# A change to a kernel

A Trainium2 kernel in raw Bass. Each change is traced through the code before it is run; then its result is given, and at the end why.

## The inputs

From the reference program:

~~~python
kernel_name = 'mk_audio_tower_d1_tok_audfeat256_r4_620835'
~~~

The reference program's inputs, by name, type and shape:

~~~text
x: float32 [128, 64, 750]
L0_tok_w: float32 [1, 64]
L0_tok_b: float32 [1]
L0_attn_Q: float32 [8, 32, 64]
L0_attn_K: float32 [8, 32, 64]
L0_attn_VO: float32 [8, 64, 64]
L0_ffn_hl_w: float32 [4, 16, 64]
L0_ffn_hl_b: float32 [4, 16]
L0_ffn_wq: float32 [4, 4, 16, 16]
L0_ffn_wk: float32 [4, 16, 16]
L0_ffn_wv: float32 [4, 16, 16]
L0_ffn_gate_w: float32 [4, 4, 64]
L0_ffn_gate_b: float32 [4, 4]
L0_ffn_ln_g: float32 [16]
L0_ffn_ln_b: float32 [16]
L0_ffn_fc1_w: float32 [16, 16]
L0_ffn_fc1_b: float32 [16]
L0_ffn_fc2_w: float32 [16, 16]
L0_ffn_fc2_b: float32 [16]
L0_ffn_fnorm_g: float32 [16]
L0_ffn_fnorm_b: float32 [16]
L0_ffn_fgate_w: float32 [4, 64]
~~~

## The kernel

This version passes the check below. Parts that the changes do not touch are left out, as marked.

~~~python
from contextlib import ExitStack
import concourse.bass as bass
from concourse import mybir
F32 = mybir.dt.float32
BF16 = mybir.dt.bfloat16
ALU = mybir.AluOpType
ACT = mybir.ActivationFunctionType
AX = mybir.AxisListType
NBATCH, NFEAT, NTIME = 128, 64, 750
KW = 8
NTOK = -(-NTIME // KW)
TP = 96
HEADS, RANK = 8, 32
NH, NE, HD = 4, 4, 16
QB = 32
WIDTH = [QB, 2 * QB, NTOK]
# ... lines 17 to 21 left out
def positive(v):
    return not isinstance(v, int) or v > 0
def exists(m, total):
    return not isinstance(m, int) or 0 <= m < total
def bcast(ap, axis, n):
    ap = ap.unsqueeze(axis)
    shape = list(ap.shape)
    shape[axis] = n
    return ap.broadcast_to(shape)
def audio_tower(nc, x, tok_w, tok_b, attn_q, attn_k, attn_vo, hl_w, hl_b, wq, wk, wv, gate_w, gate_b,
                ln_g, ln_b, fc1_w, fc1_b, fc2_w, fc2_b, fnorm_g, fnorm_b, fgate_w, out):
    with ExitStack() as ctx:
        def sb(name, shape, dt=F32):
            return ctx.enter_context(nc.sbuf_tensor(name, shape, dt))
        def sem(name):
            return ctx.enter_context(nc.semaphore(name))
        psum = ctx.enter_context(nc.psum_tensor("psum", [128, 8, 512], F32))
        ident_w = sb("ident_w", [128, 130])
        ident = ident_w[:, 0:128]
        neg_half = sb("neg_half", [TP, 16])
# ... lines 42 to 48 stand in the diff
        zeroed2 = sem("zeroed2")
        zeroed3 = sem("zeroed3")
        zeroed4 = sem("zeroed4")
        pool_own = sem("pool_own")
        consts_ready = sem("consts_ready")
        tok_loaded = sem("tok_loaded")
# ... lines 55 to 69 stand in the diff
        tok_maxed = sem("tok_maxed")
        tok_shifted = sem("tok_shifted")
# ... lines 72 to 79 left out
        h_pooled = sem("h_pooled")
        x_pairs = x.rearrange("(p two) f t -> p (two f) t", two=2)
# ... lines 82 to 104 stand in the diff
        ln_rstd = sem("ln_rstd")
        ln_done = sem("ln_done")
        at_turned = sem("at_turned")
        at_xT = sem("at_xT")
        at_projected = sem("at_projected")
        at_q = sem("at_q")
        at_scored = sem("at_scored")
        at_maxed = sem("at_maxed")
        at_shifted = sem("at_shifted")
        at_exped = sem("at_exped")
        at_summed = sem("at_summed")
        at_inverted = sem("at_inverted")
        at_normed = sem("at_normed")
        at_pturned = sem("at_pturned")
        at_pT = sem("at_pT")
        at_mixed = sem("at_mixed")
        at_cT = sem("at_cT")
        at_out = sem("at_out")
        at_added = sem("at_added")
# ... lines 124 to 138 stand in the diff
        wk_s = sb("wk_s", [HD, NH, HD])
        wvT = sb("wvT", [HD, NH, HD])
        m_s = sb("m_s", [HD, NH, NE, HD])
        aq = sb("aq", [NFEAT + 1, NE, NH, 32])
        wsx = sb("wsx", [NFEAT + 1, NH, 32])
        wtok = sb("wtok", [NFEAT + 1, 2, NH, HD])
# ... lines 145 to 149 left out
        b1 = sb("b1", [NFEAT, 1])
# ... lines 151 to 161 left out
        q3 = sb("q3", [128, 2, 4, NJ, NE, QB])
        va = sb("va", [TP, 2, 4, NH, 32])
        nz = sb("nz", [TP, 2, 4, NH, HD])
        resid = sb("resid", [TP, NH, HD])
# ... lines 166 to 175 stand in the diff
        gs = sb("gs", [TP, 2, 16])
        gr = sb("gr", [TP, 2, 16])
        yy = sb("yy", [TP, 2, 256])
        st = sb("st", [TP, 2, 2, 4, 16])
# ... lines 180 to 186 stand in the diff
        fo = sb("fo", [TP, 2, 256])
# ... lines 188 to 190 left out
        fm = sb("fm", [TP, 2, 4])
# ... lines 192 to 197 stand in the diff
            y_made y_sum y_cent y_sq y_var y_eps y_rstd y_mul y_gam fx_made r1_fxt r1_fxc r1_fc1 r1_hx h_masked r1_fc2 t_made z_made
            z_sum z_cent z_sq z_var z_eps z_rstd z_mul z_gam fo_made r1_fot r1_foc r1_fl fl_maxed fl_shifted fl_exped
            fl_summed fl_inv fl_w fo_mul ho_made causal_set"""
        S = {n: sem(n) for n in names3.split()}
# ... lines 202 to 208 left out
        F_ = psum[:, 0, :]
        def front_bank(g, e):
            return psum[:, (e + 1) % 4 if isinstance(g, int) and g == 0 else 0, 0:4 * TP]
        SJ = [psum[:, 2, NH * WIDTH[1]:NH * (WIDTH[1] + WIDTH[0])].rearrange("p (n u) -> p n u", n=NH),
              psum[:, 2, 0:NH * WIDTH[1]].rearrange("p (n u) -> p n u", n=NH),
              psum[:, 1, 0:NH * WIDTH[2]].rearrange("p (n u) -> p n u", n=NH)]
        CT = psum[:, 5, 0:NE * TP]
# ... lines 216 to 222 left out
        def _(sp):
# ... lines 224 to 267 left out
            for g2 in range(2):
                sp.wait_ge(out_done[g2], 16 * NQUAD // 2)
        @block.gpsimd
        def _(pool):
            pool.memset(ident_w[:, :], 0.0).then_inc(zeroed, 1)
            pool.memset(neg_half[:, :], -0.5).then_inc(zeroed, 1)
            pool.memset(xs[:, :, NTIME:NTOK * KW], 0.0).then_inc(zeroed, 1)
# ... lines 275 to 278 left out
            pool.affine_select(out=ident, in_=ident, compare_op=ALU.not_equal, fill=1.0,
# ... lines 280 to 286 stand in the diff
                pool.wait_ge(x_weighted_a, p + 1)
                pool.tensor_tensor(w[:, 0:4, :], w[:, 0:4, :], w[:, 4:8, :], ALU.add).then_inc(x_fold, 1)
            def tokens(q):
                for v in range(V1):
                    fold(q, v)
            tokens(0)
            with pool.Fori(1, NPAIR // V1) as q:
                tokens(q)
            def ln_power(g):
                pool.wait_ge(ln_var, g + 1)
# ... lines 297 to 315 stand in the diff
            cA = causA[:, :].rearrange("p (e t) -> p e t", e=NE)
            pool.affine_select(out=cA, in_=cA, compare_op=ALU.not_equal, fill=1.0, base=0,
                               pattern=[[0, NE], [-1, QB]], channel_multiplier=1).then_inc(causal_set, 1)
# ... lines 319 to 327 stand in the diff
            def guard(m, v, g):
                pool.wait_ge(c_normed, m + 1)
                pool.wait_ge(f_va, g + 1)
                o = o3[:, v // 4, v % 4, :, :, :]
                pool.tensor_tensor(o, o, bcast(nz[:, v // 4, v % 4, :, :], 2, NE), ALU.mult).then_inc(c_guarded, 1)
            def gates(g, g2):
                pool.wait_ge(g_inv, g + 1)
                e = ge[:, g2, :].rearrange("p (a e) -> p a e", e=NE)
                pool.tensor_tensor(e, e, bcast(gr[:, g2, :], 2, NE), ALU.mult).then_inc(g_gs, 1)
                pool.wait_ge(g_gs, g + 1)
                o = o3[:, g2, :, :, :, :].rearrange("p b n e d -> p (b n e) d")
                pool.tensor_tensor(o, o, bcast(ge[:, g2, :], 2, HD), ALU.mult).then_inc(g_mul, 1)
            def norm_square(g, g2, k, cent, sq):
                pool.wait_ge(cent, g + 1)
                pool.tensor_tensor(ysq[:, g2, k, :], yc[:, g2, k, :], yc[:, g2, k, :], ALU.mult).then_inc(sq, 1)
# ... lines 343 to 367 left out
            def experts(q):
                for v in range(V2):
# ... lines 370 to 396 left out
                    if v % 4 == 3 and exists(g + 2, NQUAD):
# ... lines 398 to 407 stand in the diff
            experts(3)
            with pool.Fori(4, NBATCH // V2 - 1) as q:
# ... lines 410 to 413 left out
        def _(pe):
            def turn(q, v):
# ... lines 416 to 420 left out
                for k in range(KW):
                    mm = pe.matmul(turned(v % 2)[:, k, 0:130], xs[:, v, k:NTOK * KW:KW], ident_w[:, :],
                                   start=True, stop=True)
                mm.then_inc(x_turned, 1)
# ... lines 425 to 430 left out
            with pe.Fori(1, NPAIR // V1) as q:
                tokens(q)
# ... lines 433 to 442 stand in the diff
                for e in range(NE):
                    c = HD * (NE * n + e)
                    mm = pe.matmul(psum[0:HD, 1, c:c + HD], wq_s[:, n, e, :], wk_s[:, n, :], start=True, stop=True)
            mm.then_inc(w_made, 1)
            pe.wait_ge(w_read, 1)
            for n in range(NH):
                pe.matmul(psum[0:NFEAT + 1, 1, 64 * n:64 * n + 64], whl[:, n, :], m_s[:, n, :, :].rearrange("p e d -> p (e d)"),
                          start=True, stop=True)
                pe.matmul(psum[0:NFEAT + 1, 2, HD * n:HD * n + HD], whl[:, n, :], wvT[:, n, :], start=True, stop=True)
                mm = pe.matmul(psum[0:NFEAT + 1, 2, 64 + HD * n:64 + HD * n + HD], whl[:, n, :], ident[0:HD, 0:HD],
                               start=True, stop=True)
# ... lines 454 to 538 stand in the diff
                    pe.wait_ge(f_qc, 4 * g)
                pe.wait_ge(ln3_done, g + 1)
                pe.transpose(F_[:, 0:TP], xn3[:, 0:2, :].rearrange("p b f -> p (b f)"), ident[0:TP, 0:TP])
                for b in range(1, 4):
                    mm = pe.transpose(F_[0:NFEAT, TP * b:TP * b + TP], xn3[:, b, :], ident[0:TP, 0:TP])
                mm.then_inc(f_turned, 1)
# ... lines 545 to 548 left out
            def front_tok(g, g2):
# ... lines 550 to 553 left out
                mm.then_inc(f_tok, 1)
# ... lines 555 to 640 left out
            def experts(q):
                for v in range(V2):
# ... lines 643 to 692 left out
                    if v % 4 == 1 and more:
                        front_tok(g + 1, f2)
                    rest(19)
                    if v % 4 == 2 and more:
                        front_q(g + 1, f2, 1)
                    if v % 4 == 3 and more:
# ... lines 699 to 714 stand in the diff
            experts(3)
            with pe.Fori(4, NBATCH // V2 - 1) as q:
# ... lines 717 to 720 left out
        def _(act):
# ... lines 722 to 725 left out
            def weigh(q, v):
# ... lines 727 to 735 left out
                ins.then_inc(x_weighted_a, 1)
            def store_h(q, v):
# ... lines 738 to 740 left out
                for b in range(2):
                    ins = act.activation(h[0:NTOK, bass.ds(2 * V1 * q + (2 * v + b), 1), :].rearrange("p o f -> p (o f)"),
                                         x_sum[0:NTOK, v, NFEAT * b:NFEAT * (b + 1)], ACT.Copy,
                                         scale=tok_r[0:NTOK, v, b:b + 1])
                ins.then_inc(h_pooled, 1)
            def tokens(q):
                for v in range(V1):
                    exp_tok(q, v)
                    weigh(q, v)
                    if exists(V1 * q + v - 2, NPAIR):
                        store_h(q if v > 1 else q - 1, (v - 2) % V1)
            tokens(0)
# ... lines 753 to 759 stand in the diff
            act.wait_ge(w_made, 2)
            act.activation(aq[:, :, :, 0:HD].rearrange("p e n d -> p n e d"),
                           psum[0:NFEAT + 1, 1, 0:256].rearrange("p (n e d) -> p n e d", n=NH, e=NE), ACT.Copy).then_inc(w_read, 1)
            act.activation(wtok[:, :, :, :].rearrange("p a n d -> p (a n d)"), psum[0:NFEAT + 1, 2, 0:128], ACT.Copy).then_inc(w_read, 1)
# ... lines 764 to 820 stand in the diff
            def front_diag(g, g2):
                act.wait_ge(f_sx, g + 1)
                for n in range(NH):
                    rows = slice(32 * n, 32 * n + 32)
                    ins = act.activation(sxd[rows, g2, :, n, :], F_[rows, 0:4 * TP].rearrange("p (b t) -> p b t", b=4)[:, :, 0:NTOK],
                                         ACT.Copy)
                ins.then_inc(f_diag, 1)
            def front_q(g, g2, e):
                act.wait_ge(f_q, 4 * g + e + 1)
                act.activation(q3[:, g2, :, :, e, :], front_bank(g, e).rearrange("p (b j t) -> p b j t", b=4, j=NJ),
                               ACT.Copy).then_inc(f_qc, 1)
            def exp3(m, v):
# ... lines 833 to 836 left out
                ins.then_inc(s_exped, 1)
# ... lines 838 to 846 left out
            def experts(q):
                for v in range(V2):
# ... lines 849 to 887 left out
                    if v % 4 == 1 and exists(G13, NQUAD):
                        g2 = (v - 13) // 4 % 2
                        act.wait_ge(r1_fc1, G13 + 1)
                        act.activation(hx[:, g2, :], R1[0:NFEAT, 0:4 * TP], ACT.Relu, bias=b1[:, :]).then_inc(r1_hx, 1)
# ... lines 892 to 897 left out
                    if v % 4 == 2 and more:
                        front_q(g + 1, f2, 1)
                    if v % 4 == 3 and more:
                        front_q(g + 1, f2, 3)
# ... lines 902 to 910 stand in the diff
            experts(0)
# ... lines 912 to 914 left out
            with act.Fori(4, NBATCH // V2 - 1) as q:
# ... lines 916 to 919 left out
        def _(dve):
            def shift_tok(q, v):
                p, v2 = V1 * q + v, v % 2
                dve.wait_ge(x_turned, p + 1)
                s = tok_s[0:NTOK, v2, :].rearrange("p (k b) -> p k b", b=2)
                dve.tensor_scalar(s, turned(v2)[:, :, 128:130], tokb[0:NTOK, :], None, ALU.add).then_inc(tok_scored, 1)
# ... lines 926 to 930 left out
            def weigh(q, v):
# ... lines 932 to 938 left out
                dve.tensor_tensor(xw[0:NTOK, v2, 0:KD, :].rearrange("p k (b f) -> p k b f", b=2),
                                  turned(v2)[:, 0:KD, 0:128].rearrange("p k (b f) -> p k b f", b=2),
                                  bcast(e.rearrange("p (k b) -> p k b", b=2)[:, 0:KD, :], 3, NFEAT), ALU.mult).then_inc(x_weighted, 1)
# ... lines 942 to 944 left out
                dve.reciprocal(tok_r[0:NTOK, v, :], tok_l[0:NTOK, v2, :]).then_inc(tok_inverted, 1)
            def sum_tok(q, v):
                p, v2 = V1 * q + v, v % 2
                dve.wait_ge(x_fold, p + 1)
                dve.tensor_reduce(x_sum[0:NTOK, v, :], xw[0:NTOK, v2, 0:4, :].rearrange("p k c -> p c k"), AX.X,
                                  ALU.add).then_inc(x_summed, 1)
            def tokens(q):
                for v in range(V1):
                    shift_tok(q, v)
# ... lines 954 to 962 stand in the diff
            dve.memset(aq[:, :, :, :], 0.0).then_inc(zeroed3, 1)
# ... lines 964 to 966 left out
            dve.memset(va[:, :, :, :, HD:32], 1.0).then_inc(zeroed4, 1)
# ... lines 968 to 970 left out
            tokens(0)
# ... lines 972 to 978 stand in the diff
                        ins = dve.bn_stats(ln_bn[:, b, :], h[:, bass.ds(4 * g + b, 1), :].rearrange("p o f -> p (o f)"))
# ... lines 980 to 1045 stand in the diff
                    ins = dve.bn_stats(l3_bn[:, b, :], h[:, bass.ds(4 * g + b, 1), :].rearrange("p o f -> p (o f)"))
                ins.then_inc(ln3_stat, 1)
                dve.wait_ge(ln3_stat, g + 1)
                dve.memset(spot[:, :], 0.0)
                for b in range(4):
                    ins = dve.bn_aggr(l3_mv[:, b, :], l3_bn[:, b, :])
                ins.then_inc(ln3_agg, 1)
                dve.wait_ge(ln3_agg, g + 1)
                dve.tensor_scalar(l3_ve[:, 0:4], l3_mv[:, 0:4, 1], EPS_LN, None, ALU.add).then_inc(ln3_var, 1)
# ... lines 1055 to 1156 left out
            def experts(q):
                for v in range(V2):
# ... lines 1159 to 1200 left out
                        norm3(m - 2, (v - 2) % V2, 2 * q + (v - 2) // 4)
                    if v % 4 == 3 and exists(g + 2, NQUAD):
# ... lines 1203 to 1215 stand in the diff
            experts(2)
            experts(3)
            with dve.Fori(4, NBATCH // V2 - 1) as q:
# ... lines 1219 to 1239 left out
~~~

## The check

Each version is built for the chip and then run in the instruction-level simulator with its race detector on. The run must end, and the outputs must be finite and agree with the reference within bounds. A version can fail by a data race, a semaphore race, a deadlock, NaN or inf, wrong values, a read of memory that it has not written, or a refusal by the build. The simulator fills memory that was never written with NaN and refuses most reads of bytes that still belong to an earlier tile.

## Change 1, to the kernel above

~~~diff
--- before.py
+++ after.py
@@ -42,7 +42,7 @@
         tokb = sb("tokb", [TP, 1])
         q_w = sb("q_w", [RANK, HEADS, NFEAT])
         k_w = sb("k_w", [RANK, HEADS, NFEAT])
-        g_w = sb("g_w", [128, HEADS * NFEAT])
+        g_w = sb("g_w", [128, 2, 128])
         vo_w = sb("vo_w", [128, HEADS // 2, NFEAT])
         h = sb("h", [TP, NBATCH, NFEAT])
         zeroed = sem("zeroed")
@@ -55,15 +55,12 @@
         attn_loaded = sem("attn_loaded")
         NPAIR = NBATCH // 2
         V1 = 4
-        xs = sb("xs", [128, V1, NTOK * KW])
         tok_s = sb("tok_s", [TP, 2, 2 * KW])
         tok_m = sb("tok_m", [TP, 2, 2])
         tok_d = sb("tok_d", [TP, 2, 2 * KW])
         tok_e = sb("tok_e", [TP, 2, 2 * KW])
         tok_l = sb("tok_l", [TP, 2, 2])
         tok_r = sb("tok_r", [TP, V1, 2])
-        xw = sb("xw", [TP, 2, KW, 128])
-        x_sum = sb("x_sum", [TP, V1, 128])
         x_loaded = [sem(f"x_loaded{i}") for i in range(V1)]
         x_turned = sem("x_turned")
         tok_scored = sem("tok_scored")
@@ -82,23 +79,27 @@
         def turned(v2):
             return psum[0:NTOK, 4 * v2:4 * v2 + 4, :].rearrange("p a (two c) -> p (a two) c", two=2)
         V2 = 8
+        V4 = 4
         NQUAD = NBATCH // 4
         HP = HEADS // 2
         NT = 3
+        TB = 32
         ln_bn = sb("ln_bn", [TP, 4, 6])
         ln_mv = sb("ln_mv", [TP, 4, 2])
         ln_ve = sb("ln_ve", [TP, 4])
         ln_rs = sb("ln_rs", [TP, 4])
         spot = sb("spot", [1, 1])
-        xn = sb("xn", [TP, 2, 4, 2, NFEAT])
-        xT = sb("xT", [128, 2, 4, 2, NTOK])
-        qs = sb("qs", [128, 2, 4, HP, TP])
-        mx = sb("mx", [128, 2, NT, 2])
-        pl = sb("pl", [128, 2, NT, 2])
-        pr = sb("pr", [128, 4, NT, 2])
-        pu = sb("pu", [128, 4, NT, 2, NTOK])
-        pT = sb("pT", [NTOK, 2, HP * TP])
-        cT = sb("cT", [128, 2, HP, TP])
+        xc = sb("xc", [TP, 4, NFEAT])
+        xn = sb("xn", [TP, V4, 4, 2, NFEAT])
+        xT = sb("xT", [128, 2, 4, TP])
+        kp = sb("kp", [128, 2, 4, HP, TP])
+        mx = sb("mx", [128, NT, 2, HP])
+        pl = sb("pl", [128, NT, 2, HP])
+        pr = sb("pr", [128, NT, 2, HP])
+        pu = sb("pu", [128, NT, 2, HP, NTOK])
+        pT = sb("pT", [NTOK, 2, 2, HP, NT, 4, TB])
+        cT = sb("cT", [128, 4, HP, TP])
+        ln_cent = sem("ln_cent")
         ln_stat = sem("ln_stat")
         ln_agg = sem("ln_agg")
         ln_var = sem("ln_var")
@@ -124,15 +125,18 @@
         g_made = sem("g_made")
         g_ready = sem("g_ready")
         at_Q = psum[:, 0, 0:4 * TP].rearrange("p (b t) -> p b t", b=4)
-        def at_S(v):
-            s = psum[:, 1 + 2 * (v % 2):3 + 2 * (v % 2), :].rearrange("p a (two c) -> p (a two) c", two=2)
-            return s[:, 0:NT, 0:2 * NTOK]
-        def at_proj(g, hp):
-            bank = hp if isinstance(g, int) and g == 0 else 0
-            return psum[:, bank, 0:4 * TP].rearrange("p (b t) -> p b t", b=4)[:, :, 0:NTOK]
-        at_P = psum[0:NTOK, 5, 0:NT * 128]
-        at_C = psum[:, 6, 0:HP * TP]
-        at_O = psum[0:TP, 7, 0:NFEAT]
+        def at_proj(half):
+            return psum[:, 7 * half, 0:4 * TP].rearrange("p (b t) -> p b t", b=4)
+        def at_bank(slot, par):
+            return psum[:, 1 + 2 * slot + par, 0:HP * NTOK]
+        def at_S(slot):
+            return psum[:, 1 + 2 * slot:3 + 2 * slot, 0:HP * NTOK].rearrange("p a (h u) -> p a h u", h=HP)
+        def at_P(ring):
+            return psum[0:NTOK, 5 + ring, :]
+        def at_C(ring):
+            return psum[:, 5 + ring, 0:HP * TP]
+        def at_O(half):
+            return psum[0:TP, 6, 0:2 * NFEAT]
         NJ = 3
         whl = sb("whl", [HD, NH, NFEAT + 1])
         wq_s = sb("wq_s", [HD, NH, NE, HD])
@@ -166,10 +170,7 @@
         mx3 = sb("mx3", [128, 2, NJ, NH])
         pu3 = sb("pu3", [128, 2, NH, NJ, NTOK])
         ct3 = sb("ct3", [128, NE, TP])
-        pT3 = sb("pT3", [NTOK, NH, NE, NJ, QB])
         r3 = sb("r3", [TP, 2, NH * NE])
-        o3 = sb("o3", [TP, 2, 4, NH, NE, HD])
-        oT = sb("oT", [128, 2, 4, TP])
         gl = sb("gl", [TP, 2, 64])
         ge = sb("ge", [TP, 2, 64])
         gm = sb("gm", [TP, 2, 16])
@@ -180,7 +181,6 @@
         yc = sb("yc", [TP, 2, 2, 256])
         ysq = sb("ysq", [TP, 2, 2, 256])
         fx = sb("fx", [TP, 2, 256])
-        fxT = sb("fxT", [NFEAT, 2, 4 * TP])
         hx = sb("hx", [NFEAT, 2, 4 * TP])
         hxm = sb("hxm", [NFEAT + 1, 2, 4 * TP])
         ft = sb("ft", [TP, 2, 256])
@@ -192,6 +192,14 @@
         fs = sb("fs", [TP, 2, 4])
         fr = sb("fr", [TP, 2, 4])
         ho = sb("ho", [TP, 2, 256])
+        with ExitStack() as early:
+            xs = early.enter_context(nc.sbuf_tensor("xs", [128, V1, NTOK * KW], F32))
+            xw = early.enter_context(nc.sbuf_tensor("xw", [TP, 2, KW, 128], F32))
+            x_sum = early.enter_context(nc.sbuf_tensor("x_sum", [TP, V1, 128], F32))
+        pT3 = sb("pT3", [NTOK, NH, NE, NJ, QB])
+        o3 = sb("o3", [TP, 2, 4, NH, NE, HD])
+        oT = sb("oT", [128, 2, 4, TP])
+        fxT = sb("fxT", [NFEAT, 2, 4 * TP])
         names3 = """ff_loaded w_made w_read ln3_stat ln3_agg ln3_var ln3_rstd ln3_done f_turned f_xT f_sx f_diag
             f_tok f_va f_q f_qc f_resid s_scored s_maxed s_shifted s_exped p_turned p_copied p_mixed c_copied c_turned c_inv c_normed
             c_guarded r0_turned r0_copied r0_gated g_added g_maxed g_shifted g_exped g_summed g_inv g_gs g_mul g_sum
@@ -280,7 +288,7 @@
                                base=0, pattern=[[-1, 128]], channel_multiplier=1).then_inc(pool_own, 1)
             pool.wait_ge(pool_own, 1)
             pool.memset(h[64:TP, :, :], 0.0).then_inc(zeroed2, 1)
-            pool.wait_ge(zeroed2, 4)
+            pool.wait_ge(zeroed2, 1)
             def fold(q, v):
                 p, w = V1 * q + v, xw[0:NTOK, v % 2, :, :]
                 pool.wait_ge(x_weighted, p + 1)
@@ -297,19 +305,36 @@
                 if positive(g):
                     pool.wait_ge(ln_done, g)
                 pool.tensor_tensor(ln_rs[:, 0:4], ln_ve[:, 0:4], neg_half[:, 0:4], ALU.pow).then_inc(ln_rstd, 1)
-            def norm_p(m, v):
-                pool.wait_ge(at_inverted, m + 1)
-                p = pu[:, v % 4, :, :, :].rearrange("p a b u -> p (a b) u")
-                pool.tensor_tensor(p, p, bcast(pr[:, v % 4, :, :].rearrange("p a b -> p (a b)"), 2, NTOK),
+            def ln_apply(g, r):
+                pool.wait_ge(ln_agg, g + 1)
+                pool.tensor_tensor(xc[:, :, :], h[:, bass.ds(4 * g, 4), :], bcast(ln_mv[:, :, 0], 2, NFEAT),
+                                   ALU.subtract).then_inc(ln_cent, 1)
+                pool.wait_ge(ln_cent, g + 1)
+                pool.wait_ge(ln_rstd, g + 1)
+                if positive(4 * (g - V4)):
+                    pool.wait_ge(at_mixed, 4 * (g - V4) + 4)
+                elif not isinstance(g, int) or g == V4:
+                    pool.wait_ge(at_mixed, 4)
+                for a in range(2):
+                    ins = pool.tensor_tensor(xn[:, r, :, a, :], xc[:, :, :], bcast(ln_rs[:, :], 2, NFEAT), ALU.mult)
+                ins.then_inc(ln_done, 1)
+            def norm_p(s, j):
+                pool.wait_ge(at_inverted, s + 1)
+                p = pu[:, j, :, :, :].rearrange("p a b u -> p (a b) u")
+                pool.tensor_tensor(p, p, bcast(pr[:, j, :, :].rearrange("p a b -> p (a b)"), 2, NTOK),
                                    ALU.mult).then_inc(at_normed, 1)
-            def attention(q):
-                for v in range(V2):
-                    m, g = V2 * q + v, 2 * q + v // 4
-                    if exists(m - 1, NBATCH):
-                        norm_p(m - 1, (v - 1) % V2)
-                    if v % 4 == 0 and exists(g + 1, NQUAD):
-                        ln_power(g + 1)
-            ln_power(0)
+            def attention(g, r):
+                for j in range(NT):
+                    s = NT * g + j
+                    if exists(s - 1, NT * NQUAD):
+                        norm_p(s - 1, (j - 1) % NT)
+                    if j == 1 and exists(g + 2, NQUAD):
+                        ln_power(g + 2)
+                    if j == 2 and exists(g + 2, NQUAD):
+                        ln_apply(g + 2, (r + 2) % V4)
+            for g in range(2):
+                ln_power(g)
+                ln_apply(g, g)
             pool.memset(causA[:, :], 0.0).then_inc(causal_set, 1)
             pool.memset(causB[:, :, :], 0.0).then_inc(causal_set, 1)
             pool.wait_ge(causal_set, 2)
@@ -319,9 +344,11 @@
             pool.affine_select(out=causB[:, :, :], in_=causB[:, :, :], compare_op=ALU.is_ge, fill=MASKED, base=0,
                                pattern=[[0, NH], [-1, QB]], channel_multiplier=1).then_inc(causal_set, 1)
             pool.wait_ge(causal_set, 4)
-            attention(0)
-            with pool.Fori(1, NBATCH // V2 - 1) as q:
-                attention(q)
+            for r in range(V4):
+                attention(r, r)
+            with pool.Fori(1, NQUAD // V4 - 1) as q:
+                for r in range(V4):
+                    attention(V4 * q + r, r)
             def power3(g):
                 pool.wait_ge(ln3_var, g + 1)
                 pool.tensor_tensor(l3_rs[:, 0:4], l3_ve[:, 0:4], neg_half[:, 0:4], ALU.pow).then_inc(ln3_rstd, 1)
@@ -398,10 +425,13 @@
                         power3(g + 2)
                     for s in (12, 18, 21, 8, 11, 17):
                         rest(s)
+            for r in range(V4 - 1):
+                attention(NQUAD - V4 + r, r)
             power3(0)
             power3(1)
-            attention(NBATCH // V2 - 1)
-            attention(NBATCH // V2)
+            attention(NQUAD - 1, V4 - 1)
+            attention(NQUAD, 0)
+            attention(NQUAD + 1, 1)
             experts(0)
             experts(1)
             experts(2)
@@ -433,10 +463,13 @@
             pe.wait_ge(x_weighted, NPAIR - 1)
             pe.wait_ge(x_weighted_a, NPAIR - 1)
             pe.wait_ge(attn_loaded, 16 * 4)
-            pe.wait_ge(zeroed2, 4)
-            for hd in range(HEADS):
-                mm = pe.matmul(psum[0:NFEAT, 0, NFEAT * hd:NFEAT * (hd + 1)], q_w[:, hd, :], k_w[:, hd, :],
-                               start=True, stop=True)
+            pe.wait_ge(zeroed2, 1)
+            for half in range(2):
+                for i in range(2):
+                    for par in range(2):
+                        hd = 2 * (2 * i + half) + par
+                        mm = pe.matmul(psum[64 * half:64 * half + 64, 0, 64 * (2 * i + par):64 * (2 * i + par) + 64],
+                                       k_w[:, hd, :], q_w[:, hd, :], start=True, stop=True)
             mm.then_inc(g_made, 1)
             pe.wait_ge(ff_loaded, FF_LOADS)
             for n in range(NH):
@@ -454,85 +487,126 @@
             mm.then_inc(w_made, 1)
             pe.wait_ge(w_read, 4)
             pe.wait_ge(g_ready, 1)
-            def turn_x(g, g2):
+            def turn_x(g, r):
                 pe.wait_ge(ln_done, g + 1)
                 if positive(4 * g):
                     pe.wait_ge(at_q, 4 * g)
                 for b in range(4):
-                    mm = pe.transpose(at_Q[:, b, :], xn[:, g2, b, :, :].rearrange("p a f -> p (a f)"), ident[0:TP, 0:TP])
+                    mm = pe.transpose(at_Q[:, b, :], xn[:, r, b, :, :].rearrange("p a f -> p (a f)"), ident[0:TP, 0:TP])
                 mm.then_inc(at_turned, 1)
-            def project(g, g2, hp):
-                if hp == 0:
+            def project(g, r, i):
+                if i == 0:
                     pe.wait_ge(at_xT, g + 1)
-                elif positive(g):
-                    pe.wait_ge(at_q, 4 * g + hp)
-                pe.matmul(at_proj(g, hp), g_w[:, 128 * hp:128 * (hp + 1)], xT[:, g2, :, 0, :],
-                          start=True, stop=True).then_inc(at_projected, 1)
-            def score(m, g, v):
-                b, g2 = v % 4, v // 4
+                else:
+                    pe.wait_ge(at_q, 4 * g + 2)
+                for half in range(2):
+                    rows = slice(64 * half, 64 * half + 64)
+                    mm = pe.matmul(at_proj(half), g_w[rows, i, :], xT[rows, r % 2, :, :], start=True, stop=True)
+                mm.then_inc(at_projected, 1)
+            def score_room(g, j):
+                s = NT * g + j
+                if j == 0:
+                    pe.wait_ge(at_q, 4 * g + 4)
+                if positive(s - 1):
+                    pe.wait_ge(at_shifted, s - 1)
+            def score(g, r, j):
+                for b in range(4):
+                    for par in range(2):
+                        rows = slice(64 * par, 64 * par + 64)
+                        mm = pe.matmul(at_bank((r + j) % 2, par)[TB * b:TB * b + TB, :],
+                                       xT[rows, r % 2, b, TB * j:TB * j + TB], kp[rows, r % 2, b, :, 0:NTOK],
+                                       start=True, stop=True)
+                mm.then_inc(at_scored, 1)
+            def turn_p(s, j, par, ring):
+                pe.wait_ge(at_normed, s + 1)
+                room = 2 * s + par - (0 if (j, par) in ((1, 1), (2, 0)) else 1)
+                if positive(room):
+                    pe.wait_ge(at_pT, room)
+                for hp in range(HP):
+                    mm = pe.transpose(at_P(ring)[:, 128 * hp:128 * hp + 128], pu[:, j, par, hp, :], ident)
+                mm.then_inc(at_pturned, 1)
+            def mix(g, r, b, ring):
                 if b == 0:
-                    pe.wait_ge(at_q, 4 * g + 4)
-                if positive(m - 1):
-                    pe.wait_ge(at_shifted, m - 1)
-                q = qs[:, g2, b, :, :].rearrange("p a t -> p (a t)")
-                for t in range(NT):
-                    mm = pe.matmul(at_S(v)[:, t, :], q[:, 128 * t:128 * (t + 1)],
-                                   xT[:, g2, b, :, :].rearrange("p a u -> p (a u)"), start=True, stop=True)
-                mm.then_inc(at_scored, 1)
-            def turn_p(m, v, par):
-                pe.wait_ge(at_normed, m + 1)
-                if positive(2 * m + par):
-                    pe.wait_ge(at_pT, 2 * m + par)
-                for t in range(NT):
-                    mm = pe.transpose(at_P[:, 128 * t:128 * (t + 1)], pu[:, v % 4, t, par, :], ident)
-                mm.then_inc(at_pturned, 1)
-            def mix(m, v, par):
-                pe.wait_ge(at_pT, 2 * m + par + 1)
-                if par == 0 and positive(m):
-                    pe.wait_ge(at_cT, m)
-                pe.matmul(at_C[64 * par:64 * par + 64, :], xn[0:NTOK, v // 4, v % 4, 0, :], pT[:, par, :],
-                          start=True, stop=True).then_inc(at_mixed, 1)
-            def give_out(m, v):
-                pe.wait_ge(at_cT, m + 1)
-                if positive(m):
-                    pe.wait_ge(at_added, m)
-                for hp in range(HP):
-                    mm = pe.matmul(at_O, cT[:, v % 2, hp, :], vo_w[:, hp, :], start=(hp == 0), stop=(hp == HP - 1))
+                    pe.wait_ge(at_pT, 2 * NT * g + 2 * NT)
+                elif b == 1 and exists(g + 1, NQUAD):
+                    pe.wait_ge(at_pT, 2 * NT * g + 2 * NT + 1)
+                elif b == 2:
+                    pe.wait_ge(at_cT, 4 * g + 2)
+                elif b == 3:
+                    pe.wait_ge(at_cT, 4 * g + 1)
+                    if exists(g + 1, NQUAD):
+                        pe.wait_ge(at_pT, 2 * NT * g + 2 * NT + 2)
+                for par in range(2):
+                    mm = pe.matmul(at_C(ring)[64 * par:64 * par + 64, :], xn[0:NTOK, r, b, 0, :],
+                                   pT[:, r % 2, par, :, :, b, :], start=True, stop=True)
+                mm.then_inc(at_mixed, 1)
+            def give_out(g, half):
+                pe.wait_ge(at_cT, 4 * g + 4)
+                if half == 1:
+                    pe.wait_ge(at_added, 2 * g + 1)
+                for b in (2 * half, 2 * half + 1):
+                    for hp in range(HP):
+                        mm = pe.matmul(at_O(half)[:, NFEAT * (b % 2):NFEAT * (b % 2) + NFEAT], cT[:, b, hp, :], vo_w[:, hp, :],
+                                       start=(hp == 0), stop=(hp == HP - 1))
                 mm.then_inc(at_out, 1)
-            def attention(q):
-                for v in range(V2):
-                    m, g, g2 = V2 * q + v, 2 * q + v // 4, (v // 4 + 1) % 2
-                    more = exists(g + 1, NQUAD)
-                    v2, v3 = (v - 2) % V2, (v - 3) % V2
-                    if exists(m - 2, NBATCH):
-                        turn_p(m - 2, v2, 0)
-                    if v % 4 == 3 and more:
-                        project(g + 1, g2, 1)
-                    if exists(m, NBATCH):
-                        score(m, g, v)
-                    if exists(m - 2, NBATCH):
-                        turn_p(m - 2, v2, 1)
-                    if v % 4 == 2 and more:
-                        turn_x(g + 1, g2)
-                    if v % 4 == 3 and more:
-                        project(g + 1, g2, 2)
-                    if exists(m - 3, NBATCH):
-                        give_out(m - 3, v3)
-                    if v % 4 == 2 and more:
-                        project(g + 1, g2, 0)
-                    if v % 4 == 3 and more:
-                        project(g + 1, g2, 3)
-                    if exists(m - 2, NBATCH):
-                        mix(m - 2, v2, 0)
-                        mix(m - 2, v2, 1)
+            def attention(g, r):
+                more, now, before, past = (exists(g + d, NQUAD) for d in (1, 0, -1, -2))
+                s, r1, b1 = NT * g, (r + 1) % V4, (r - 1) % V4
+                if now:
+                    score_room(g, 0)
+                if more:
+                    turn_x(g + 1, r1)
+                if now:
+                    score(g, r, 0)
+                if before:
+                    if past:
+                        pe.wait_ge(at_cT, 4 * (g - 2) + 3)
+                    turn_p(s - 2, 1, 0, 0)
+                if past:
+                    give_out(g - 2, 0)
+                if before:
+                    turn_p(s - 2, 1, 1, 0)
+                if now:
+                    score_room(g, 1)
+                if more:
+                    project(g + 1, r1, 0)
+                if now:
+                    score(g, r, 1)
+                if past:
+                    give_out(g - 2, 1)
+                if before:
+                    turn_p(s - 1, 2, 0, 0)
+                if more:
+                    project(g + 1, r1, 1)
+                if now:
+                    score_room(g, 2)
+                if before:
+                    if past:
+                        pe.wait_ge(at_added, 2 * (g - 2) + 2)
+                    turn_p(s - 1, 2, 1, 1)
+                if now:
+                    score(g, r, 2)
+                    turn_p(s, 0, 0, 0)
+                if before:
+                    mix(g - 1, b1, 0, 1)
+                    mix(g - 1, b1, 1, 0)
+                if now:
+                    if before:
+                        pe.wait_ge(at_cT, 4 * (g - 1) + 1)
+                    turn_p(s, 0, 1, 1)
+                if before:
+                    mix(g - 1, b1, 2, 0)
+                    mix(g - 1, b1, 3, 1)
             turn_x(0, 0)
-            for hp in range(HP):
-                project(0, 0, hp)
+            for i in range(2):
+                project(0, 0, i)
             pe.wait_ge(x_weighted, NPAIR)
             pe.wait_ge(x_weighted_a, NPAIR)
-            attention(0)
-            with pe.Fori(1, NBATCH // V2 - 1) as q:
-                attention(q)
+            for r in range(V4):
+                attention(r, r)
+            with pe.Fori(1, NQUAD // V4 - 1) as q:
+                for r in range(V4):
+                    attention(V4 * q + r, r)
             pe.wait_ge(causal_set, 4)
             def front_turn(g, g2):
                 if positive(g):
@@ -699,16 +773,18 @@
                         front_q(g + 1, f2, 3)
                     if exists(m - 1, NBATCH):
                         mix3(m - 1, (v - 1) % V2)
-            attention(NBATCH // V2 - 1)
+            for r in range(V4):
+                attention(NQUAD - V4 + r, r)
             pe.wait_ge(at_q, HP * NQUAD)
             front_turn(0, 0)
-            attention(NBATCH // V2)
+            attention(NQUAD, 0)
             front_sx(0, 0)
+            attention(NQUAD + 1, 1)
             front_tok(0, 0)
-            pe.wait_ge(at_shifted, NBATCH)
+            pe.wait_ge(at_shifted, NT * NQUAD)
             for e in range(NE):
                 front_q(0, 0, e)
-            pe.wait_ge(at_added, NBATCH)
+            pe.wait_ge(at_added, 2 * NQUAD)
             experts(0)
             experts(1)
             experts(2)
@@ -753,7 +829,8 @@
             with act.Fori(1, NPAIR // V1) as q:
                 tokens(q)
             act.wait_ge(g_made, 1)
-            act.activation(g_w[0:NFEAT, :], psum[0:NFEAT, 0, :], ACT.Copy, scale=float(NFEAT) ** -0.5).then_inc(g_ready, 1)
+            act.activation(g_w[:, :, :].rearrange("p i c -> p (i c)"), psum[:, 0, 0:256], ACT.Copy,
+                           scale=float(NFEAT) ** -0.5).then_inc(g_ready, 1)
             act.wait_ge(w_made, 1)
             act.activation(m_s[:, :, :, :].rearrange("p n e d -> p (n e d)"), psum[0:HD, 1, 0:256], ACT.Copy,
                            scale=float(HD) ** 0.5).then_inc(w_read, 1)
@@ -764,57 +841,69 @@
             act.activation(wsx[:, :, 0:HD], psum[0:NFEAT + 1, 2, 64:128].rearrange("p (n d) -> p n d", n=NH), ACT.Copy).then_inc(w_read, 1)
             store_h(NPAIR // V1 - 1, V1 - 2)
             store_h(NPAIR // V1 - 1, V1 - 1)
-            def copy_xT(g, g2):
+            def copy_xT(g, r):
                 act.wait_ge(at_turned, g + 1)
-                for par in range(2):
-                    rows = slice(64 * par, 64 * par + 64)
-                    ins = act.activation(xT[rows, g2, :, par, :], at_Q[rows, :, 0:NTOK], ACT.Copy)
-                ins.then_inc(at_xT, 1)
-            def copy_q(g, g2, hp):
-                act.wait_ge(at_projected, 4 * g + hp + 1)
-                act.activation(qs[:, g2, :, hp, 0:NTOK], at_proj(g, hp), ACT.Copy).then_inc(at_q, 1)
-            def exp_s(m, v):
-                act.wait_ge(at_shifted, m + 1)
-                p = pu[:, v % 4, :, :, :].rearrange("p a b u -> p (a b u)")
+                act.activation(xT[:, r % 2, :, :].rearrange("p b t -> p (b t)"),
+                               at_Q.rearrange("p b t -> p (b t)"), ACT.Copy).then_inc(at_xT, 1)
+            def copy_k(g, r, i):
+                act.wait_ge(at_projected, 2 * g + i + 1)
+                for half in range(2):
+                    act.activation(kp[:, r % 2, :, 2 * i + half, :], at_proj(half), ACT.Copy).then_inc(at_q, 1)
+            def exp_s(s, j):
+                act.wait_ge(at_shifted, s + 1)
+                p = pu[:, j, :, :, :].rearrange("p a b u -> p (a b u)")
                 act.activation(p, p, ACT.Exp).then_inc(at_exped, 1)
-            def copy_pT(m, par):
-                act.wait_ge(at_pturned, 2 * m + par + 1)
-                if positive(2 * m + par - 1):
-                    act.wait_ge(at_mixed, 2 * m + par - 1)
-                act.activation(pT[:, par, :], at_P, ACT.Copy).then_inc(at_pT, 1)
-            def copy_cT(m, v):
-                act.wait_ge(at_mixed, 2 * m + 2)
-                if positive(m - 1):
-                    act.wait_ge(at_out, m - 1)
-                act.activation(cT[:, v % 2, :, :].rearrange("p a t -> p (a t)"), at_C, ACT.Copy).then_inc(at_cT, 1)
-            def attention(q):
-                for v in range(V2):
-                    m, g, g2 = V2 * q + v, 2 * q + v // 4, (v // 4 + 1) % 2
-                    more = exists(g + 1, NQUAD)
-                    if exists(m - 2, NBATCH):
-                        copy_pT(m - 2, 0)
-                    if exists(m - 3, NBATCH):
-                        copy_cT(m - 3, (v - 3) % V2)
-                    if v % 4 == 3 and more:
-                        copy_q(g + 1, g2, 1)
-                    if exists(m - 2, NBATCH):
-                        copy_pT(m - 2, 1)
-                    if v % 4 == 2 and more:
-                        copy_xT(g + 1, g2)
-                    if v % 4 == 3 and more:
-                        copy_q(g + 1, g2, 2)
-                    if v % 4 == 3 and more:
-                        copy_q(g + 1, g2, 3)
-                    if v % 4 == 2 and more:
-                        copy_q(g + 1, g2, 0)
-                    if exists(m, NBATCH):
-                        exp_s(m, v)
+            def copy_pT(g, r, j, par, ring):
+                s = NT * g + j
+                act.wait_ge(at_pturned, 2 * s + par + 1)
+                if j == 0 and par == 0 and exists(g - 2, NQUAD):
+                    act.wait_ge(at_mixed, 4 * (g - 2) + 4)
+                act.activation(pT[:, r % 2, par, :, j, :, :].rearrange("p h b t -> p h (b t)"),
+                               at_P(ring).rearrange("p (h c) -> p h c", h=HP), ACT.Copy).then_inc(at_pT, 1)
+            def copy_cT(g, b, ring):
+                act.wait_ge(at_mixed, 4 * g + b + 1)
+                if b == 0 and positive(2 * g):
+                    act.wait_ge(at_out, 2 * g)
+                act.activation(cT[:, b, :, :].rearrange("p a t -> p (a t)"), at_C(ring), ACT.Copy).then_inc(at_cT, 1)
+            def attention(g, r):
+                more, now, before = (exists(g + d, NQUAD) for d in (1, 0, -1))
+                s, r1, b1 = NT * g, (r + 1) % V4, (r - 1) % V4
+                if before:
+                    exp_s(s - 1, 2)
+                if more:
+                    copy_xT(g + 1, r1)
+                if before:
+                    copy_pT(g - 1, b1, 1, 0, 0)
+                    copy_pT(g - 1, b1, 1, 1, 0)
+                if more:
+                    copy_k(g + 1, r1, 0)
+                if now:
+                    exp_s(s, 0)
+                if before:
+                    copy_pT(g - 1, b1, 2, 0, 0)
+                if more:
+                    copy_k(g + 1, r1, 1)
+                if before:
+                    copy_pT(g - 1, b1, 2, 1, 1)
+                if now:
+                    exp_s(s + 1, 1)
+                    copy_pT(g, r, 0, 0, 0)
+                if before:
+                    copy_cT(g - 1, 0, 1)
+                    copy_cT(g - 1, 1, 0)
+                if now:
+                    copy_pT(g, r, 0, 1, 1)
+                if before:
+                    copy_cT(g - 1, 2, 0)
+                    copy_cT(g - 1, 3, 1)
             copy_xT(0, 0)
-            for hp in range(HP):
-                copy_q(0, 0, hp)
-            attention(0)
-            with act.Fori(1, NBATCH // V2 - 1) as q:
-                attention(q)
+            for i in range(2):
+                copy_k(0, 0, i)
+            for r in range(V4):
+                attention(r, r)
+            with act.Fori(1, NQUAD // V4 - 1) as q:
+                for r in range(V4):
+                    attention(V4 * q + r, r)
             def front_xT(g):
                 act.wait_ge(f_turned, g + 1)
                 act.activation(x3T[0:NFEAT, :, :].rearrange("p b t -> p (b t)"), F_[0:NFEAT, 0:4 * TP], ACT.Copy).then_inc(f_xT, 1)
@@ -902,9 +991,11 @@
                     rest(19)
                     rest(7)
                     rest(20)
-            attention(NBATCH // V2 - 1)
+            for r in range(V4):
+                attention(NQUAD - V4 + r, r)
             front_xT(0)
-            attention(NBATCH // V2)
+            attention(NQUAD, 0)
+            attention(NQUAD + 1, 1)
             front_diag(0, 0)
             for e in range(NE):
                 front_q(0, 0, e)
@@ -954,9 +1045,6 @@
                     if exists(V1 * q + v - 2, NPAIR):
                         sum_tok(q if v > 1 else q - 1, (v - 2) % V1)
                     weigh(q, v)
-            dve.memset(xT[:, :, :, :, :], 0.0).then_inc(zeroed2, 1)
-            dve.memset(qs[:, :, :, :, NTOK:TP], 0.0).then_inc(zeroed2, 1)
-            dve.memset(g_w[64:128, :], 0.0).then_inc(zeroed2, 1)
             dve.memset(gT[:, :, :], 0.0).then_inc(zeroed3, 1)
             dve.memset(fc1[:, :], 0.0).then_inc(zeroed3, 1)
             dve.memset(fc2[:, :], 0.0).then_inc(zeroed3, 1)
@@ -972,7 +1060,7 @@
             with dve.Fori(1, NPAIR // V1) as q:
                 tokens(q)
             dve.wait_ge(h_pooled, 2)
-            dve.wait_ge(zeroed2, 4)
+            dve.wait_ge(zeroed2, 1)
             def ln_stats(g, part):
                 if part == 0:
                     for b in range(4):
@@ -980,66 +1068,56 @@
                     ins.then_inc(ln_stat, 1)
                 else:
                     dve.wait_ge(ln_stat, g + 1)
+                    if positive(g):
+                        dve.wait_ge(ln_done, g)
                     dve.memset(spot[:, :], 0.0)
                     for b in range(4):
                         ins = dve.bn_aggr(ln_mv[:, b, :], ln_bn[:, b, :])
                     ins.then_inc(ln_agg, 1)
                     dve.wait_ge(ln_agg, g + 1)
                     dve.tensor_scalar(ln_ve[:, 0:4], ln_mv[:, 0:4, 1], EPS_LN, None, ALU.add).then_inc(ln_var, 1)
-            def ln_apply(g, g2):
-                dve.wait_ge(ln_rstd, g + 1)
-                if positive(8 * (g - 1)):
-                    dve.wait_ge(at_mixed, 8 * (g - 1))
-                for b in range(4):
-                    ins = dve.tensor_scalar(xn[:, g2, b, :, :], h[:, bass.ds(4 * g + b, 1), :].broadcast_to([TP, 2, NFEAT]),
-                                            ln_mv[:, b, 0:1], ln_rs[:, b:b + 1], ALU.subtract, ALU.mult)
-                ins.then_inc(ln_done, 1)
-            def shift(m, v):
-                s = at_S(v).rearrange("p a (b u) -> p a b u", b=2)
-                dve.wait_ge(at_scored, m + 1)
-                dve.tensor_reduce(mx[:, v % 2, :, :], s, AX.X, ALU.max).then_inc(at_maxed, 1)
-                dve.wait_ge(at_maxed, m + 1)
-                if positive(2 * (m - 4) + 2):
-                    dve.wait_ge(at_pturned, 2 * (m - 4) + 2)
-                dve.tensor_tensor(pu[:, v % 4, :, :, :], s, bcast(mx[:, v % 2, :, :], 3, NTOK), ALU.subtract)\
-                   .then_inc(at_shifted, 1)
-            def sums(m, v):
-                dve.wait_ge(at_exped, m + 1)
-                dve.tensor_reduce(pl[:, v % 2, :, :], pu[:, v % 4, :, :, :], AX.X, ALU.add).then_inc(at_summed, 1)
-                dve.wait_ge(at_summed, m + 1)
-                if positive(m - 3):
-                    dve.wait_ge(at_normed, m - 3)
-                dve.reciprocal(pr[:, v % 4, :, :], pl[:, v % 2, :, :]).then_inc(at_inverted, 1)
-            def add_out(m):
-                dve.wait_ge(at_out, m + 1)
-                hm = h[:, bass.ds(m, 1), :].rearrange("p o f -> p (o f)")
-                dve.tensor_tensor(hm, at_O, hm, ALU.add).then_inc(at_added, 1)
-            def attention(q):
-                for v in range(V2):
-                    m, g, g2 = V2 * q + v, 2 * q + v // 4, (v // 4 + 1) % 2
-                    more = exists(g + 1, NQUAD)
-                    if v % 4 == 2 and more:
-                        ln_apply(g + 1, g2)
-                    if exists(m - 1, NBATCH):
-                        sums(m - 1, (v - 1) % V2)
-                    if exists(m, NBATCH):
-                        shift(m, v)
-                    if v % 4 == 3 and exists(g + 2, NQUAD):
-                        ln_stats(g + 2, 0)
-                    if v % 4 == 0 and more:
-                        ln_stats(g + 1, 1)
-                    if exists(m - 3, NBATCH):
-                        add_out(m - 3)
+            def shift(s, r, j):
+                sc = at_S((r + j) % 2)
+                dve.wait_ge(at_scored, s + 1)
+                dve.tensor_reduce(mx[:, j, :, :], sc, AX.X, ALU.max).then_inc(at_maxed, 1)
+                dve.wait_ge(at_maxed, s + 1)
+                if positive(2 * (s - NT) + 2):
+                    dve.wait_ge(at_pturned, 2 * (s - NT) + 2)
+                dve.tensor_tensor(pu[:, j, :, :, :], sc, bcast(mx[:, j, :, :], 3, NTOK), ALU.subtract).then_inc(at_shifted, 1)
+            def sums(s, j):
+                dve.wait_ge(at_exped, s + 1)
+                dve.tensor_reduce(pl[:, j, :, :], pu[:, j, :, :, :], AX.X, ALU.add).then_inc(at_summed, 1)
+                dve.wait_ge(at_summed, s + 1)
+                if positive(s - NT + 1):
+                    dve.wait_ge(at_normed, s - NT + 1)
+                dve.reciprocal(pr[:, j, :, :], pl[:, j, :, :]).then_inc(at_inverted, 1)
+            def add_out(g, half):
+                dve.wait_ge(at_out, 2 * g + half + 1)
+                hm = h[:, bass.ds(4 * g + 2 * half, 2), :]
+                dve.tensor_tensor(hm, at_O(half).rearrange("p (b f) -> p b f", b=2), hm, ALU.add).then_inc(at_added, 1)
+            def attention(g, r):
+                for j in range(NT):
+                    s = NT * g + j
+                    if exists(s, NT * NQUAD):
+                        shift(s, r, j)
+                    if exists(s - 1, NT * NQUAD):
+                        sums(s - 1, (j - 1) % NT)
+                    if j < 2 and exists(g - 2, NQUAD):
+                        add_out(g - 2, j)
+                    if j < 2 and exists(g + 2, NQUAD):
+                        ln_stats(g + 2, j)
             ln_stats(0, 0)
             ln_stats(0, 1)
             sum_tok(NPAIR // V1 - 1, V1 - 2)
             sum_tok(NPAIR // V1 - 1, V1 - 1)
-            ln_apply(0, 0)
             dve.wait_ge(h_pooled, NPAIR)
             ln_stats(1, 0)
-            attention(0)
-            with dve.Fori(1, NBATCH // V2 - 1) as q:
-                attention(q)
+            ln_stats(1, 1)
+            for r in range(V4):
+                attention(r, r)
+            with dve.Fori(1, NQUAD // V4 - 1) as q:
+                for r in range(V4):
+                    attention(V4 * q + r, r)
             dve.wait_ge(ff_loaded, FF_LOADS)
             def stats3(g):
                 for b in range(4):
@@ -1203,13 +1281,16 @@
                         stats3(g + 2)
                     for s in (8, 21, 20, 14, 13, 7, 18, 12, 16, 15, 10, 9):
                         rest(s)
-            dve.wait_ge(at_added, 8)
+            for r in range(V4 - 1):
+                attention(NQUAD - V4 + r, r)
+            dve.wait_ge(at_added, 4)
             stats3(0)
             apply3(0)
             stats3(1)
-            attention(NBATCH // V2 - 1)
-            attention(NBATCH // V2)
-            dve.wait_ge(at_added, NBATCH)
+            attention(NQUAD - 1, V4 - 1)
+            attention(NQUAD, 0)
+            attention(NQUAD + 1, 1)
+            dve.wait_ge(at_added, 2 * NQUAD)
             front_va(0, 0)
             experts(0)
             experts(1)
~~~

### Trace

1. Hunks in order.
- `g_w` becomes [128, 2, 128]. `xs`, `xw` and `x_sum` move into a closed `early` stack, and `pT3`, `o3`, `oT`, `fxT` are allocated after it.
- `xc` is new; `xn` gets four slots; `xT` loses its zero half; `kp` replaces `qs`; `mx`, `pl`, `pr`, `pu` have three slots; `pT`, `cT` grow.
- PSUM: `at_Q` bank 0, `at_proj` banks 0 and 7, `at_S` banks 1-4, `at_P`/`at_C` banks 5 and 6, `at_O` bank 6.
- Pool: `zeroed2` wait 1, `ln_apply` moved here, `norm_p` per step s = 3g+j.
- PE and ACT: G matmuls, projection, scores, turns, mixes and copies rewritten per quad g.
- DVE: three memsets removed; shift and sums per step, add_out per half. Tails of all engines now run g = 28..33.

2. Space. Bytes per partition: `g_w` -1024, `xn` +4096, `xc` +1024, `xT` -2944, `pT` 3072 to 24576, `cT` +3072, `pu` and `kp` unchanged in size. The overlay puts 6144+8192+3072+3072 = 20480 over 12032+8192+2048 = 22272, so it saves 20480. The net is about +5 KiB. Several allocations are left out, so the total cannot be formed.

3. Overlay. Does a late buffer collide with token data? The late tensors lie over `xs`, `xw`, `x_sum`. Their visible uses are in the experts phase. PE runs after `pe.wait_ge(x_weighted, NPAIR)`, and `dve.wait_ge(h_pooled, NPAIR)` follows the last reads of `x_sum`. None of the four is memset in a printed line; lines 964-966 and 968-970 are left out.

4. Removed memsets. `zeroed2` now has one increment, the pool memset of `h[64:TP]`. The three printed waits ask for 1. `g_w` is fully written from `psum[:, 0, 0:256]`: halves 0 and 1 fill 128 partitions, and 64*(2i+par) covers columns 0..255. `kp` and `xT` are copied at full width 96, so no pad remains unwritten. Rows 94 and 95 of `h` are zero, so `xn` there is finite.

5. Algebra. `k_w` as lhsT and `q_w` as rhs give G[f', f]. `kp[f,u]` = sum over f' of G[f',f]·x[f',u], and the score is x[f,t]·kp[f,u], which is q·k. Head 2(2i+half)+par goes to hp = 2i+half with rows 64·par, as `vo_w` expects. The score lands on partition 32b+t; the transpose column is 128hp+32b+t; `pT[:, r % 2, par, :, :, b, :]` reads (hp, j, t), 384 columns in t order. The result agrees with the old one.

6. Legality. Score moving width is 4*94 = 376 and turns are 512 columns, each one bank. The Trainium skill warns that different row tiles may not write one bank at once. Project half 0 goes to bank 0 and half 1 to bank 7; score par 0 and par 1 go to adjacent banks. Mix has a single row tile and two column tiles. All Pool operands are SBUF.

7. Bank 7 at the start. `project(0, 0, i)` is issued before `pe.wait_ge(x_weighted, NPAIR)`, with only NPAIR - 1 = 63 awaited, and pair 63 occupies `turned(1)`, banks 4-7. Is bank 7 still being read? PE waits for `g_ready` and `w_read` 4, which ACT raises after its weighing of pair 63. `turn_x(0, 0)` waits `ln_done` 1; Pool raised that after `ln_agg` 1, which DVE raised after its token loop. The skill gives both engines strict FIFO queues, and those increments sit on later instructions of the same engine. The reads are finished.

8. Layer norm ring. DVE's part 1 for g waits `ln_done` g before overwriting `ln_mv`. Pool's `ln_apply` waits `ln_agg`, its own `ln_cent`, and `ln_rstd`. Slot g%4 waits `at_mixed` 4(g-4)+4; at g = 4 the elif gives 4. The mix of g-4 is the last reader. The first two quads precede the loop, and `h_pooled` 64 precedes `ln_stats(1, 0)`.

9. `at_S`. The slot is (r+j)%2, equal to s%2 because 3g+j and g+j have one parity. Step s waits `at_shifted` s-1, so step s-2 has been read. `pu[:, j]` waits `at_pturned` 2(s-3)+2, both turns of s-3. `pr` waits `at_normed` s-2, the norm of s-3.

10. Bank 5 in trip g: turns (g-1, j1, 0), (j1, 1), (j2, 0), (g, j0, 0), then mixes 1 and 2. The first waits `at_cT` 4(g-2)+3, the old mix 2, and room 2s'-1, the old j0 turn. Next, (1,1) and (2,0) wait for the immediately preceding copy. (g, j0, 0) waits `at_pT` 2s-1, the copy of (j2, 0). Mix 1 waits 6(g-1)+7, and mix 2 waits `at_cT` +2. Every overwrite is covered.

11. Bank 6: give_out 0, give_out 1, turn (j2, 1), mix 0, turn (g, j0, 1), mix 3. give_out 0 waits `at_cT` 4(g-2)+4; give_out 1 waits `at_added` 2(g-2)+1; the turn waits `at_added` 2(g-2)+2. Mix 0 waits `at_pT` 6(g-1)+6, turn j0 waits `at_cT` 4(g-1)+1, and mix 3 waits `at_pT` 6(g-1)+8. Does the first matmul of the second `at_O` group destroy the first group? It clears bits, not data, and the first group is finished.

12. SBUF reuse. `xT` and `kp` slot (g+1)%2 are rewritten after `turn_x(g + 1)`, which follows PE's scores of g-1; matmuls complete in order. `pT` slot g%2 waits `at_mixed` 4(g-2)+4 at j = 0. `cT` waits `at_out` 2(g-1) when quad g-1 is copied.

13. Deadlock, middle trip g = 8, s = 24. PE's `score(8,0)` needs `at_q` 36, from ACT's previous trip. Turn 22 needs `norm_p(22)`, Pool's previous trip. DVE does shift 24, sums 23, add_out(6,0); exp 23 opens ACT's trip. give_out(6,1) needs that add_out. Turn 23 needs norm 23 at Pool j = 0. `score(8,2)` follows add_out(6,1), which follows sums 24, fed by exp 24; ACT does that after copies already fed. ACT's copies 0 and 1 precede the j0 par 1 copy, as PE issues them. No cycle.

14. Ends. At g = 0 `before` and `past` suppress the old waits. The loops cover g = 4..27. At g = 32, mix 1's extra wait disappears with its turn, and `at_pT` 192 already covers bank 5. `at_q` 128, `at_shifted` 96 and `at_added` 64 match the totals. `dve.wait_ge(at_added, 4)` covers quads 0 and 1 for stats3. Pool's power3(0) waits on DVE, which needs Pool only through trip 30. `front_tok` precedes the `at_added` wait while bank 6 may still be read; its bank stands in left-out lines 550-553.

15. Weighing. No certain fault emerged. The riskiest accesses are the first write to bank 7, closed by `pe.wait_ge(g_ready, 1)` with `pe.wait_ge(ln_done, g + 1)`, and the shared bank 6, closed by `pe.wait_ge(at_added, 2 * (g - 2) + 2)`. The unformed space total and the hidden bank of `front_tok` remain as risks. The forecast is a pass.

Verdict before the run: it passes the check (chance of passing: 75 in 100).

### Result

The version passed the check. It also gave the right result on a Trainium2 chip.

## Why change 1 passed

A near version failed with a data race:

~~~text
PsumBankConflict: PSUM bank conflict (core 0): Activation READ(psum) and the earlier PE WRITE(psum) both use PSUM bank 5, partitions 0-31, and nothing orders them: the earlier instruction is PE instruction #616 and engine Activation is only synchronized with PE instructions through #612.
Prior Instruction I-1395 :  PE Matmult out=[dt.float32@psum_set+2944:[[4096, 94], [1, 128]]] in=[dt.float32@ident_w_set:[[130, 128], [1, 128]], dt.float32@pu_set+1410:[[2256, 128], [1, 94]]] start_tensor_calc=True stop_tensor_calc=True is_transpose=True tile_size=(128, 128) tile_position=(0, 0)  update:S[at_pturned]++1
[cut]
~~~

From that version to this one:

~~~diff
--- before.py
+++ after.py
@@ -520,6 +520,7 @@
             def turn_p(s, j, par, ring):
                 pe.wait_ge(at_normed, s + 1)
-                if positive(2 * s + par - 1):
-                    pe.wait_ge(at_pT, 2 * s + par - 1)
+                room = 2 * s + par - (0 if (j, par) in ((1, 1), (2, 0)) else 1)
+                if positive(room):
+                    pe.wait_ge(at_pT, room)
                 for hp in range(HP):
                     mm = pe.transpose(at_P(ring)[:, 128 * hp:128 * hp + 128], pu[:, j, par, hp, :], ident)
@@ -559,10 +560,10 @@
                     score(g, r, 0)
                 if before:
+                    if past:
+                        pe.wait_ge(at_cT, 4 * (g - 2) + 3)
                     turn_p(s - 2, 1, 0, 0)
                 if past:
                     give_out(g - 2, 0)
                 if before:
-                    if past:
-                        pe.wait_ge(at_cT, 4 * (g - 2) + 4)
                     turn_p(s - 2, 1, 1, 0)
                 if now:
~~~

The easiest break is the double turn through bank 5: `turn_p(s - 2, 1, 0, 0)` and `turn_p(s - 2, 1, 1, 0)` both use ring 0, so the second overwrites what `copy_pT(g - 1, b1, 1, 0, 0)` must still read.

For (j, par) = (1, 1) the turn's index is 2s+1. The copy of index 2s is the (2s+1)th increment of `at_pT`, so the wait must be 2s+1. The line `room = 2 * s + par - (0 if (j, par) in ((1, 1), (2, 0)) else 1)` gives exactly that, and 2s for (2, 0), whose predecessor in bank 5 is (1, 1).

The near version waited for `2 * s + par - 1`, here only 2s, one copy short. Its message names the write at `psum_set+2944`, that is 5·512+384, reading `pu_set+1410`, that is 15·94: j = 1, par = 1, hp = 3, the last transpose of that turn. Activation was synchronized through #612, four short of #616: likely the end of the (1, 0) turn, in trip g = 1, where `past` is false and no `give_out` stands between.

The deciding rule, from the message and the PSUM page, is that two engines' accesses to one bank and the same partitions must be ordered. The near version on a chip: not run.

The trace in hindsight. Step 10 decided it: "(1,1) and (2,0) wait for the immediately preceding copy" is the very wait the near version lacked, and its list of turns and mixes in bank 5 is right. Steps 11 and 12 closed bank 6 and the SBUF rings by correct counts. Step 2 could not form the space total, step 3 left the unprinted lines 964-966 and 968-970 open, and step 14 left `front_tok`'s bank open; the build and the run settle those for the simulator, and the correct chip result agrees.

To carry over. When a kernel turns two results in a row through one PSUM bank, list that bank's accesses in issue order and check that each overwrite's wait counts the copy of the immediately preceding occupant, not the one before it.
